# A change to a kernel

A Trainium2 kernel in raw Bass for eight cores. Each change is traced through the code before it is run; then its result is given, and at the end why.

## The inputs

From the reference program:

~~~python
kernel_name = 'mk_vit_tower_cls_d2_tok_img512_r4_559c61'
~~~

The reference program's inputs, by name, type and shape, before any split over the cores:

~~~text
x: float32 [8, 32, 32, 29]
cls_tok: float32 [1, 1, 128]
L0_tok_W: float32 [29, 128]
L0_attn_Wq: float32 [128, 512]
L0_attn_Wk: float32 [128, 512]
L0_attn_Wv: float32 [128, 1024]
L0_attn_Wo: float32 [1024, 128]
L0_attn_bo: float32 [128]
L0_attn_gamma: float32 [128]
L0_attn_beta: float32 [128]
L0_ffn_W_q: float32 [128, 1024]
L0_ffn_keys: float32 [8, 64, 2, 64]
L0_ffn_down_embed: float32 [16384, 128]
L0_ffn_up_embed: float32 [16384, 128]
L1_attn_kernel: float32 [3, 128, 128]
L1_ffn_r_w1: float32 [128, 32]
L1_ffn_r_b1: float32 [32]
L1_ffn_r_w2: float32 [32, 3]
L1_ffn_r_b2: float32 [3]
L1_ffn_wq0: float32 [128, 128]
L1_ffn_wk0: float32 [128, 128]
L1_ffn_wv0: float32 [128, 128]
L1_ffn_wo0: float32 [128, 128]
L1_ffn_wq1: float32 [128, 128]
L1_ffn_wk1: float32 [128, 64]
L1_ffn_wv1: float32 [128, 64]
L1_ffn_wo1: float32 [128, 128]
L1_ffn_wq2: float32 [128, 128]
L1_ffn_wk2: float32 [128, 16]
L1_ffn_wv2: float32 [128, 16]
L1_ffn_wo2: float32 [128, 128]
~~~

## The kernel

This version passes the check below. Parts that the changes do not touch are left out, as marked.

~~~python
import math
from contextlib import ExitStack
import numpy as np
import concourse.bass as bass
from concourse import mybir
FP32 = mybir.dt.float32
I32 = mybir.dt.int32
FR = mybir.dt.float32r
ALU = mybir.AluOpType
ACT = mybir.ActivationFunctionType
AX = mybir.AxisListType.X
CORES = 8
IMAGES = 2
SEQ = 1025
F = 29
D = 128
H0, K0 = 8, 64
NE_HEADS, NKEYS, DKEY, TOPK = 8, 64, 64, 16
# ... lines 19 to 21 left out
T = 114
NT = 9
SP = T * NT
CH = 342
NC = SP // CH
LAST = SEQ - (NT - 1) * T
BANK = 512
RUN = [TOPK // (i + 1) for i in range(TOPK)]
START = [sum(RUN[:i]) for i in range(TOPK)]
NCAND = sum(RUN)
SINGLES = next(i for i in range(TOPK) if RUN[i] == 1)
REMOVED = -3.0e38
UNITS = H0 * NT
# ... lines 35 to 38 left out
LN_EPS = 1e-5
# ... lines 40 to 66 left out
STAGED = 3
# ... lines 68 to 93 left out
def look_steps(slot):
    return [(lt, step) for lt in range(LOOKS_IN) for step in range(len(LOOK_AT)) if tile_slot(lt) + LOOK_AT[step] == slot]
def pool_steps(slot):
    return [(lt, step) for step in (3, 2, 0, 1) for lt in range(LOOKS_IN) if tile_slot(lt) + POOL_AT[step] == slot]
# ... lines 98 to 104 stand in the diff
        for p, slots in enumerate(OWN_KEYS):
            if s in slots[:NC]:
                jobs.append((s, 0, "k", p + 1, slots.index(s)))
            if s == slots[NC]:
                jobs.append((s, 0, "q", p + 1, 0))
# ... lines 110 to 127 left out
        for kind, slots in (("e", OWN_WEIGHTS_T), ("u", OWN_EXPERTS), ("y", OWN_TOKENS)):
            if s in slots:
                jobs.append((s, 2, kind, 0, slots.index(s)))
        jobs += [(s, 2, "s", 0, 2 * lt + side) for lt in range(LOOKS_IN + 1) for side in range(2)
                 if s == tile_slot(lt) + 3 * side]
# ... lines 133 to 138 stand in the diff
def shift(stage, n):
    return [("shift", 2 * (stage // NC) + n, stage % NC)] if stage < STAGES2 else []
# ... lines 141 to 174 left out
def jobs_at(slot, place):
    return [i for i, job in enumerate(JOBS) if job[:2] == (slot, place)]
def is_pair(job):
    return job[2] in "kq"
def pairs_before(i):
    return sum(is_pair(job) for job in JOBS[:i])
def projections_before(i):
    return sum(job[2] in "kqv" for job in JOBS[:i])
def job_of(kind, n, c):
    return next(i for i in range(len(JOBS)) if JOBS[i][2:] == (kind, n, c))
def moves_of(i):
# ... lines 186 to 194 stand in the diff
    with ctx:
        def sb(name, shape, dt=FP32):
            return ctx.enter_context(nc.sbuf_tensor(name, shape, dt))
        def signal(name):
            return ctx.enter_context(nc.semaphore(name))
        ps = ctx.enter_context(nc.psum_tensor("ps", [128, 8 * BANK], FP32))
        def banks(first, n, p, w):
            return ps[0:p, first * BANK:(first + n) * BANK].rearrange("p (n w) -> p n w", n=n)[:, :, 0:w]
        ident = sb("ident", [128, 128])
        sum_row = sb("sum_row", [128, 128])
        marks = sb("marks", [128, 3, 2, K1])
        mark = sb("mark", [128, 3])
        q_sign = sb("q_sign", [128, 1])
        k_sign = sb("k_sign", [128, 1])
        ones1 = sb("ones1", [1, 128])
        rank_i = sb("rank_i", [T, NT], I32)
        rank = sb("rank", [T, NT])
        base_ = sb("base", [128, NT, D])
        base = base_[0:T, :, :]
        w_tok = sb("w_tok", [F, D])
        w_k0 = sb("w_k0", [D, H0 * K0])
        w_q0 = sb("w_q0", [D, H0 * K0])
        w_vo = sb("w_vo", [D, H0, D])
        w_o0 = sb("w_o0", [D, H0, D])
        bo_t = sb("bo_t", [T, D])
# ... lines 220 to 241 left out
        xin = sb("xin", [T, NT, F])
        h = sb("h", [T, NT, D])
        h_new = sb("h_new", [T, NT, D])
        xn = sb("xn", [T, NT, D])
        xnT = sb("xnT", [D, SP])
        y = sb("y", [T, NT, D])
        stats = sb("stats", [T, NT, 6])
# ... lines 249 to 255 left out
        ring = rings[:, 0:2 * SP].rearrange("p (r w) -> p r w", r=2)
        mask_rows = rings[:, 2 * SP:].rearrange("p (r w) -> p r w", r=3)
        def mrow(u):
            return mask_rows[:, u % 3, 2 * (u // 3):2 * (u // 3) + SEQ]
        def first_key(g):
            return mask_rows[:, :, 2 * H0 * g:2 * H0 * (g + 1)].rearrange("p j (h a) -> p j h a", a=2)[:, :, :, 0]
        first_over = sb("first_over", [T, 3, H0])
        first_T = sb("first_T", [H0, CH])
# ... lines 264 to 269 stand in the diff
        small = sb("small", [128, 64])
        token_sums = sb("token_sums", [128, 2, 3])
# ... lines 272 to 284 left out
        k_all, o = place("k_all", 0, [128, H0, SP], FR)
        v_all, o = place("v_all", o, [KEYS, H0, KT, D])
        q_high, o = place("q_high", o, [128, 4, CH], FR)
        q_rest, o = place("q_rest", o, [128, 4, CH], FR)
# ... lines 289 to 294 stand in the diff
        k1T = big[:, SP:2 * SP]
        w_qT = big[:, 0:D]
        v1 = big[0:T, 2 * SP:2 * SP + NT * D].rearrange("p (t n) -> p t n", t=NT)
        o = 2 * SP + NT * D
        pt1 = big[0:T, o:o + 2 * SP].rearrange("p (r k q) -> p r k q", r=2, k=NT)
# ... lines 300 to 318 left out
        best = sb("best", [T, 2, NE_HEADS, TOPK])
        look_sum = sb("look_sum", [T, 2, NE_HEADS])
# ... lines 321 to 332 stand in the diff
        dve_setup = signal("dve_setup")
        setup_ps = signal("setup_ps")
# ... lines 335 to 341 stand in the diff
        tok_ready = signal("tok_ready")
        tok_read = signal("tok_read")
        STAGES = ("first", "lookup", "second", "argmin", "last")
        xn_ready = [signal(f"xn_ready_{stage_}") for stage_ in STAGES]
        xnT_ps = [signal(f"xnT_ps_{stage_}") for stage_ in STAGES]
        xnT_ready = [signal(f"xnT_ready_{stage_}") for stage_ in STAGES]
        job_ps = signal("job_ps")
        high_done = signal("high_done")
        rest_done = signal("rest_done")
        moved = [signal(f"moved_{n}") for n in range(STAGED)]
        fuse_ps = signal("fuse_ps")
        fuse_sb = signal("fuse_sb")
# ... lines 354 to 441 left out
        look_ready = signal("look_ready")
# ... lines 443 to 474 stand in the diff
            for s in range(2):
# ... lines 476 to 484 left out
            for t, v in ((gamma_t, gamma), (beta_t, beta)):
                load_late(t[:], bass.AP(v.tensor, 0, [[0, T], [1, D]]))
# ... lines 487 to 489 left out
            load_late(rw2[:], r_w2)
# ... lines 491 to 497 stand in the diff
                    sp.wait_ge(score_ps, 2 * PHASE + 6 * (pair - 4) + 6)
                for j, rows in enumerate((low, high)):
                    to = (2 * pair % H0 + j, slice(CH * c, CH * (c + 1)))
                    move(i, k_all[low, to[0], to[1]], pair_high, rows)
                    move(i, k_all[high, to[0], to[1]], pair_rest, rows)
            def move_queries(i, pair):
                if pair >= 2:
                    sp.wait_ge(score_ps, 6 * (pair - 1))
                for j, rows in enumerate((low, high)):
# ... lines 507 to 513 stand in the diff
                    move_keys(i, pair, c)
                if kind == "q":
                    move_queries(i, pair)
            def load_routes():
                sp.wait_ge(routes_free, 1)
                for i, nkv in enumerate(KV_OPTS):
                    sp.dma_start(w_all[:, i, 0:D], wq[i]).then_inc(routes_loaded, 16)
# ... lines 521 to 527 left out
            def finish():
                for c in range(NC):
                    first, end = 3 * c, min(3 * c + 3, NT - 1)
                    sp.wait_ge(ring_read, through_ring("out", c, 0))
                    sp.dma_start(out[T * first:T * end, :].rearrange("(t p) d -> p t d", p=T),
                                 y[:, first:end, :]).then_inc(stored, 16)
                sp.dma_start(out[T * (NT - 1):SEQ, :], y[0:LAST, NT - 1, :]).then_inc(stored, 16)
            load_routes()
            finish()
            sp.wait_ge(stored, 16 * (NC + 1))
# ... lines 538 to 552 stand in the diff
                                    pattern=[[-32, 4], [0, 32]], channel_multiplier=1)
            for n, (first, width) in enumerate(((2 * K1, K1), (K1, K1), (3 * K1, 2))):
                nc.gpsimd.affine_select(out=marks[:, n, :, 0:width], in_=marks[:, n, :, 0:width],
                                        compare_op=ALU.not_equal, fill=1.0, base=-first,
                                        pattern=[[-64, 2], [-1, width]], channel_multiplier=1)
            nc.gpsimd.iota(rank_i[:], pattern=[[-T, NT]], base=RANK0,
                           channel_multiplier=-1).then_inc(pool_setup, 1)
            done = [0]
            def link(ins):
                done[0] += 1
                ins.then_inc(pool_seq, 1)
                pool.wait_ge(pool_seq, done[0])
            def candidates(n, parts=(0, 1)):
# ... lines 566 to 575 left out
                if 1 in parts:
                    w = TOPK - SINGLES
                    nc.gpsimd.tensor_tensor(sums[:, :, START[SINGLES]:NCAND], sx[:, :, SINGLES:TOPK],
                                            sy[:, :, 0:1].broadcast_to([T, NE_HEADS, w]),
                                            ALU.add).then_inc(cand_ready, 1)
# ... lines 581 to 634 left out
            nc.gpsimd.memset(p1ring[:, :, SEQ:SP], 0.0).then_inc(p1_pads, 1)
# ... lines 636 to 639 left out
            for k in range(2):
                pool.wait_ge(rs_part, k + 1)
                nc.gpsimd.partition_all_reduce(small[0:T, 4 + k:5 + k], small[0:T, 2 + k:3 + k], T,
                                               bass.bass_isa.ReduceOp.max).then_inc(rs_all, 1)
        @block.scalar
# ... lines 645 to 653 stand in the diff
                nc.scalar.activation(xnT[:, 0:last_].rearrange("p (c w) -> p c w", c=NC - 1), banks(0, NC - 1, D, CH),
                                     ACT.Copy, accum_out=token_sums[:, n, 0:1]).then_inc(xnT_ready[k], 1)
                nc.scalar.activation(xnT[:, last_:SEQ], ps[:, (NC - 1) * BANK:(NC - 1) * BANK + SEQ - last_],
# ... lines 657 to 664 stand in the diff
                    act.wait_ge(top_ready, n - 1)
                copy(sims[:, n % 2, :], ps[0:T, 7 * BANK:8 * BANK]).then_inc(sim_sb, 1)
# ... lines 667 to 669 left out
            def look_hidden(g):
                act.wait_ge(hexp_ps, g + 1)
                tiles = hexp[:, g // NC, 3 * (g % NC):3 * (g % NC) + 3, :]
                copy(tiles.rearrange("p t c -> p (t c)"),
                     ps[0:T, 7 * BANK:7 * BANK + 3 * NCAND]).then_inc(hidden_sb, 1)
            def look_tokens(g):
                act.wait_ge(tokens_ps, NC + g + 1)
                c = g % NC
                copy(xnT_look[:, CH * c:CH * (c + 1)], ps[:, 7 * BANK:7 * BANK + CH]).then_inc(tokens_sb, 1)
# ... lines 679 to 681 left out
            def weights_T(n):
                act.wait_ge(wexpT_ps, n)
                copy(wexpT.rearrange("p (c w) -> p c w", c=NC), banks(3, 3, NCAND, CH)).then_inc(wexpT_sb, 1)
            def stream():
# ... lines 686 to 695 left out
                def high_part(i):
# ... lines 697 to 709 left out
                    if kind == "t":
                        act.wait_ge(tokens_ps, c + 1)
                        copy(xnT_peer[:, CH * c:CH * (c + 1)], ps[:, 7 * BANK:7 * BANK + CH]).then_inc(tokens_sb, 1)
# ... lines 713 to 724 left out
                    if kind == "y":
                        act.wait_ge(xnT_ps[2], c + 1)
                        copy(xnT[:, CH * c:CH * (c + 1)], ps[:, 7 * BANK:7 * BANK + CH]).then_inc(xnT_ready[2], 1)
                        return
                    if kind == "w":
                        act.wait_ge(setup_ps, c + 1)
                        half = 4 * 2 * DKEY
                        dst = (look_qT[:, 0:half], look_qT[:, half:2 * half], look_keysT, w_down[:],
                               w_sim[:, 0:BANK], w_sim[:, BANK:2 * BANK])[c]
                        copy(dst, ps[:, 7 * BANK:7 * BANK + dst.shape[1]]).then_inc(setup_sb, 1)
                        return
                    act.wait_ge(job_ps, projections_before(i) + 1)
                    bank = ps[:, job_bank(i) * BANK:(job_bank(i) + 1) * BANK]
                    if kind == "v":
                        if n >= H0:
                            act.wait_ge(pv_done, 2 * H0 + n - H0 + 1)
# ... lines 741 to 752 stand in the diff
                        act.wait_ge(score_ps, s + 1)
                        if s >= 2:
                            act.wait_ge(masked, s - 1)
                        copy(ring[:, s % 2, :].rearrange("p (c w) -> p c w", c=NC),
                             banks(0, 3, T, CH)).then_inc(score_sb, 1)
# ... lines 758 to 766 left out
                    if (s - 8) % 3 == 0 and 0 <= c < ALL_CHUNKS:
# ... lines 768 to 770 left out
                        copy(oT[:, c % 2, :], ps[:, 6 * BANK:6 * BANK + CH]).then_inc(oT_ready, 1)
# ... lines 772 to 831 left out
            def routed_setup():
# ... lines 833 to 836 left out
                for i, (kind, g, c) in enumerate(BUILDS):
# ... lines 838 to 842 left out
                    if kind == "q":
                        copy(dst, src).then_inc(build_high, 1)
# ... lines 845 to 847 left out
            def result_chunk(gc):
                g, c = gc // NC, gc % NC
                act.wait_ge(pv3_quad, (gc + 1) * NT)
                copy(o2T[:, g, CH * c:CH * (c + 1)], ps[:, 6 * BANK:6 * BANK + CH]).then_inc(o3_sb, 1)
            def routed_attention():
                for m in range(QUADS + 1):
                    if m < QUADS:
                        kk = LAST if m % NT == NT - 1 else T
                        for n in (2 * m, 2 * m + 1):
                            act.wait_ge(s3_ps, n + 1)
                            if n >= 4:
                                act.wait_ge(pv3_quad, n // 2 - 1)
                            nc.scalar.activation(p2[0:kk, n % 4, :, :], banks(pair_banks("score", n, 0), 2, kk, CH),
# ... lines 861 to 875 stand in the diff
            gelu(1)
            weights_T(1)
            act.wait_ge(q1_ps, 4)
            copy(w_qT, ps[:, 7 * BANK:7 * BANK + D]).then_inc(q1_act, 1)
            summed_T(3, 0)
            nc.scalar.activation(small[0:1, 62:63], ones1[:, 0:1], ACT.Exp)
            routed_setup()
# ... lines 883 to 901 stand in the diff
                link(last)
            RSTD_STEPS = 12
# ... lines 904 to 907 left out
            def rstd_step(step, eps, first=0, end=NT):
                r, a, c, v = (rst[:, i, first:end] for i in range(4))
                if step == 0:
                    for t in range(first, end):
                        last = nc.vector.bn_aggr(mv[:, t, :], stats[:, t, :])
                    return last
                if step == 1:
                    return nc.vector.tensor_scalar_add(v, mv[:, first:end, 1], eps)
                if step == 2:
                    return nc.vector.tensor_scalar(r.bitcast(I32), v.bitcast(I32), -0.5, 1597463007.0,
                                                   ALU.mult, ALU.add)
                if step % 3 == 0:
                    return nc.vector.tensor_tensor(a, r, r, ALU.mult)
                if step % 3 == 1:
                    return nc.vector.scalar_tensor_tensor(c, a, -0.5, v, ALU.mult, ALU.mult)
                return nc.vector.scalar_tensor_tensor(r, c, 1.5, r, ALU.add, ALU.mult)
# ... lines 924 to 926 left out
            def rstd_of(src, eps):
                stats_of(src)
                rstd(eps)
            def normalise(dst, src, first=0, end=NT):
                for t in range(first, end):
                    last = nc.vector.tensor_scalar(dst[:, t, :], src[:, t, :], mv[:, t, 0:1],
                                                   rst[:, 0, t:t + 1], ALU.subtract, ALU.mult)
                return last
            def over_tiles(v):
                return v[:].rearrange("p (a n) -> p a n", a=1).broadcast_to([T, NT, D])
            def wide(v):
                return v[:].rearrange("p (c j) d -> p c (j d)", c=NC)
# ... lines 939 to 999 left out
            def post_step(g, k):
# ... lines 1001 to 1006 left out
                if k == 0:
# ... lines 1008 to 1015 left out
                    nc.vector.tensor_tensor(tiles, ps[0:T, at:at + 3 * D], tiles,
                                            ALU.add).then_inc(first_added, 1)
# ... lines 1018 to 1034 left out
                elif k <= 29:
                    last = rstd_step(k - 18, LN_EPS, first, end)
                else:
                    normalise(sum_, res, first, end).then_inc(look_ready, 1)
                    return
# ... lines 1040 to 1055 stand in the diff
                        at = 3 * early % UNITS
                        dve.wait_ge(prob_ready, 3 * early + 3)
                        nc.vector.reciprocal(rrec[:, at:at + 3], rowsum[:, at:at + 3]).then_inc(over_sums_ready, 1)
                        if early % H0 == H0 - 1:
# ... lines 1060 to 1064 left out
                            nc.vector.tensor_tensor(first_over[:], first_key(g), over,
                                                    ALU.mult).then_inc(first_over_ready, 1)
# ... lines 1067 to 1339 left out
            def ring_step(kind, n, c):
# ... lines 1341 to 1348 left out
                elif kind == "shift":
                    part = slice(CH * c, CH * (c + 1))
# ... lines 1351 to 1354 left out
                elif kind == "sum":
                    over = small[0:T, 20:20 + 3 * 4]
                    nc.vector.reciprocal(over, bank[0:T, 0:3 * 4]).then_inc(ring_read, 1)
# ... lines 1358 to 1361 left out
                elif kind == "norm":
                    part = (slice(None), n // NC, slice(CH * (n % NC), CH * (n % NC + 1)))
                    nc.vector.tensor_tensor(o2T[part], o2T[part], bank[:, 0:CH], ALU.mult).then_inc(ring_read, 1)
                else:
# ... lines 1366 to 1382 stand in the diff
            expert_weights(2)
            both_cases()
            dve.wait_ge(eout_ps, 1)
            link(nc.vector.tensor_tensor(wide(h_new), banks(3, 3, T, 3 * D), wide(h_new), ALU.add))
            rstd_of(h_new, LN_EPS)
            dve.wait_ge(tokens_ps, NC + GROUPS)
            normalise(xn, h_new).then_inc(xn_ready[3], 1)
            add_attended()
            dve.wait_ge(xnT_ps[3], 1)
            normalise(xn, h).then_inc(xn_ready[4], 1)
            routed_setup()
        @block.tensor
        def _(pe_):
            def mm(out_, lhsT, rhs, start=True, stop=True):
                return nc.tensor.matmul(out_, lhsT, rhs, start=start, stop=stop)
# ... lines 1398 to 1426 left out
            def tokens_T(src, width, first=0):
                for t in range(NT):
                    at = (first + t // 3) * BANK + (t % 3) * T
                    last = nc.tensor.transpose(ps[0:width, at:at + T], src[:, t, :], ident[0:T, 0:T])
                return last
            def by_token(first, xT_, rhs):
                for t in range(NT):
                    at = (first + t // 3) * BANK + (t % 3) * D
                    last = mm(ps[0:T, at:at + D], xT_[:, T * t:T * (t + 1)], rhs)
                return last
# ... lines 1437 to 1450 stand in the diff
                   w_sim[:, side * BANK:(side + 1) * BANK]).then_inc(sim_ps, 1)
            def expert_output(n):
                pe_.wait_ge(wexp_ready, n + 1)
                tokens_T(wexp[:, n, :, :], NCAND, 3).then_inc(wexpT_ps, 1)
# ... lines 1455 to 1462 stand in the diff
                    dst = ps[:, first + n * D:first + (n + 1) * D]
                    if c < 2:
                        last = nc.tensor.transpose(dst, w_vo[:, hh, :], ident[:])
# ... lines 1466 to 1468 left out
            def stream():
# ... lines 1470 to 1519 left out
                def job(i):
# ... lines 1521 to 1550 left out
                    bank = ps[:, job_bank(i) * BANK:(job_bank(i) + 1) * BANK]
                    if kind == "v":
                        if (n, c) == (0, 0):
                            pe_.wait_ge(fuse_sb, 4)
                        src = xnT_peer if n >= H0 else xnT
                        for t in range(3 * c, min(3 * c + 3, KT)):
# ... lines 1557 to 1566 stand in the diff
                    last.then_inc(job_ps, 1)
                def first_values(n):
# ... lines 1569 to 1576 left out
                def first_keys_T(g):
# ... lines 1578 to 1581 left out
                    for j in range(3):
                        at = 5 * BANK + T * j
                        last = nc.tensor.transpose(ps[0:H0, at:at + T], first_over[:, j, :], ident[0:T, 0:T])
                    last.then_inc(first_T_ps, 1)
                def first_keys(g):
# ... lines 1587 to 1589 left out
                    for j in range(3):
                        at = first_bank(g) * BANK + D * j
# ... lines 1592 to 1599 stand in the diff
                        image, c_, head = block_of(s // 3)
                        r = s % 3
# ... lines 1602 to 1617 left out
                    if 0 <= cc < ALL_CHUNKS:
                        image, c_, head = block_of(cc)
                        if j == 0:
# ... lines 1621 to 1623 left out
                            if c_ == 0:
                                last_v = job_of("v", H0 * image + head, NC - 1)
                                pe_.wait_ge(high_done, projections_before(last_v) + 1)
# ... lines 1627 to 1632 left out
                    for i in jobs_at(s, 1):
                        job(i)
# ... lines 1635 to 1640 stand in the diff
                            at = (3 + kt // 4) * BANK + (kt % 4) * T
                            last = nc.tensor.transpose(ps[:, at:at + T], mrow(u)[:, 1 + KEYS * kt:1 + KEYS * (kt + 1)],
                                                       ident[0:T, 0:T])
# ... lines 1644 to 1822 left out
            def routed_attention():
                for item in PLAN:
# ... lines 1825 to 1827 left out
                        pair_scores(item[1])
                    elif item[0] == "values":
# ... lines 1830 to 1845 stand in the diff
            routed_attention()
_INS = ['x', 'cls_tok', 'L0_tok_W', 'L0_attn_Wq', 'L0_attn_Wk', 'L0_attn_Wv', 'L0_attn_Wo', 'L0_attn_bo',
# ... lines 1848 to 1872 left out
    last = a[19:]
# ... lines 1874 to 1879 left out
~~~

## The check

Each version is built for the chip and then run in the instruction-level simulator with its race detector on. The run must end, and the outputs must be finite and agree with the reference within bounds. A version can fail by a data race, a semaphore race, a deadlock, NaN or inf, wrong values, a read of memory that it has not written, or a refusal by the build. The simulator fills memory that was never written with NaN and refuses most reads of bytes that still belong to an earlier tile.

## Change 1, to the kernel above

~~~diff
--- before.py
+++ after.py
@@ -98,7 +98,8 @@
 def look_exps(slot):
     return [lt for lt in range(LOOKS_IN) if slot == tile_slot(lt) + 9]
 def lookahead_jobs():
-    jobs = [(-1, 0, "k", 0, c) for c in range(NC)] + [(-1, 0, "q", 0, 0)] + [(-1, 0, "m", 0, c) for c in range(4)]
+    jobs = [(-1, 0, "m", 0, c) for c in range(2)] + [(-1, 0, "q", 0, 0)] + [(-1, 0, "k", 0, c) for c in range(NC)]
+    jobs += [(-1, 0, "m", 0, c) for c in range(2, 4)]
     for s in range(STREAM + LAST_SLOTS):
         if s % 3 == 0 and 0 <= s // 3 - 3 < ALL_CHUNKS:
             jobs.append((s, 0, "o", 0, s // 3 - 3))
@@ -133,6 +134,8 @@
     return jobs
 JOBS = lookahead_jobs()
 FIRST_JOBS = sum(job[0] < 0 for job in JOBS)
+FIRST_BANKS = (6, 7, 6, 7, 0, 1, 6, 7)
+FIRST_PAIRS = 1 + NC
 def maxima(stage):
     p, c = stage // NC, stage % NC
     return [("max", g * NT + t, part) for g in (2 * p, 2 * p + 1) for t in range(3 * c, 3 * c + 3) for part in range(NC)]
@@ -186,9 +189,12 @@
     return 4 if JOBS[i][2] == "k" else 8
 def moved_through(i):
     n = pairs_before(i)
-    return 16 * sum(moves_of(k) for k in range(i + 1) if is_pair(JOBS[k]) and (n - pairs_before(k)) % STAGED == 0)
+    return 16 * sum(moves_of(k) for k in range(FIRST_JOBS, i + 1)
+                    if is_pair(JOBS[k]) and (n - pairs_before(k)) % STAGED == 0)
+def staged_at(i):
+    return pairs_before(i) % FIRST_PAIRS if i < FIRST_JOBS else (pairs_before(i) - FIRST_PAIRS) % STAGED
 def job_bank(i):
-    return i if i < FIRST_JOBS else 7
+    return FIRST_BANKS[i] if i < FIRST_JOBS else 7
 def vit_kernel(nc, x, cls_tok, W, Wq, Wk, Wv, Wo, bo, gamma, beta, W_q, keys, down, up, qkv,
                r_w1, r_b1, r_w2, r_b2, wq, wk, wv, wo, pe, out):
     ctx = ExitStack()
@@ -264,6 +270,7 @@
         first_token = sb("first_token", [D, H0, H0 + 1])
         first_value = sb("first_value", [H0, IMAGES, D])
         xinT = ring[0:F, 0, :]
+        xinT_peer = ring[0:F, 1, :]
         spare = xin[:].rearrange("p t f -> p (t f)")
         own_stats = spare[:, 0:6 * NT].rearrange("p (t n) -> p t n", t=NT)
         own_rst = spare[:, 6 * NT:10 * NT].rearrange("p (i t) -> p i t", i=4)
@@ -289,6 +296,9 @@
         pair_rest, o = place("pair_rest", o, [128, STAGED, CH], FR)
         pair_high = nc.alloc_sbuf_tensor_at("pair_high", [128, STAGED, CH], FR, offset=nc.lookup_mloc(base_).addr)
         pt_whole, o = place("pt_whole", o, [KEYS, 2, KT * CH])
+        pt_at = nc.lookup_mloc(pt_whole).addr
+        first_high = nc.alloc_sbuf_tensor_at("first_high", [128, FIRST_PAIRS, CH], FR, offset=pt_at)
+        first_rest = nc.alloc_sbuf_tensor_at("first_rest", [128, FIRST_PAIRS, CH], FR, offset=pt_at + 4 * FIRST_PAIRS * CH)
         xnT_peer, o = place("xnT_peer", o, [D, SP])
         w_vT = chosen[:, 0:H0 * D].rearrange("p (h n) -> p h n", h=H0)
         q1T = big[:, 0:SP]
@@ -321,12 +331,18 @@
         look_over = sb("look_over", [T, 2, NE_HEADS])
         wexp = sb("wexp", [T, IMAGES, NT, NCAND])
         hexp = sb("hexp", [T, IMAGES, NT, NCAND])
+        xin_peer = wexp[:, 0, :, :].rearrange("p t c -> p (t c)")[:, 0:NT * F].rearrange("p (t f) -> p t f", f=F)
         wexpT = stage[0:NCAND, 0:SP]
         value_sb = stage[0:T, 4 * NE_HEADS * NCAND:4 * NE_HEADS * NCAND + 3 * D].rearrange("p (j d) -> p j d", j=3)
         def prob_of(n):
             return prob[:, n % 4, :, :]
         max_high = sb("max_high", [T, UNITS], FR)
-        loaded = signal("loaded")
+        qk_loaded = signal("qk_loaded")
+        vo_loaded = signal("vo_loaded")
+        bo_loaded = signal("bo_loaded")
+        ident_ready = signal("ident_ready")
+        first_q_moved = signal("first_q_moved")
+        first_k_moved = signal("first_k_moved")
         cls_loaded = signal("cls_loaded")
         xin_zero = signal("xin_zero")
         pool_setup = signal("pool_setup")
@@ -335,7 +351,7 @@
         setup_sb = signal("setup_sb")
         tok_w_loaded = signal("tok_w_loaded")
         late_loaded = signal("late_loaded")
-        x_loaded = signal("x_loaded")
+        x_loaded = [[signal(f"x_loaded_{b}_{c}") for c in range(NC)] for b in range(IMAGES)]
         stored = signal("stored")
         xT_ps = signal("xT_ps")
         xT_ready = signal("xT_ready")
@@ -443,32 +459,35 @@
         tokens_ps = signal("tokens_ps")
         tokens_sb = signal("tokens_sb")
         hidden_sb = signal("hidden_sb")
-        NLOAD = [0]
         NLATE = [0]
         LOOKS = 2 * LOOKS_IN
         block = ctx.enter_context(nc.Block())
         @block.sync
         def _(sp):
-            sp.dma_start(base[:], pe.rearrange("(t p) d -> p t d", p=T)).then_inc(cls_loaded, 16)
             sp.dma_start(w_tok[:], W).then_inc(tok_w_loaded, 16)
             xs = x.rearrange("b h w f -> b (h w) f")
-            def load_image(b):
-                xb = xs[b, :, :]
-                sp.dma_start(xin[1:T, 0, :], xb[0:T - 1, :]).then_inc(x_loaded, 16)
-                sp.dma_start(xin[:, 1:NT - 1, :], xb[T - 1:T * (NT - 1) - 1, :]
-                             .rearrange("(t p) f -> p t f", p=T)).then_inc(x_loaded, 16)
-                sp.dma_start(xin[0:LAST, NT - 1, :], xb[T * (NT - 1) - 1:SEQ - 1, :]).then_inc(x_loaded, 16)
+            def load_image(b, dst):
+                rows = xs[b, :, :]
+                for c in range(NC):
+                    def part(p, end, j, j_end):
+                        first = CH * c + 3 * p + j - 1
+                        count = (end - p) * (j_end - j)
+                        sp.dma_start(dst[p:end, 3 * c + j:3 * c + j_end, :].rearrange("p j f -> p (j f)"),
+                                     rows[first:first + count, :].rearrange("(p j) f -> p (j f)", j=j_end - j)
+                                     ).then_inc(x_loaded[b][c], 16)
+                    part(int(c == 0), T - int(c == NC - 1), 0, 3)
+                    if c == 0:
+                        part(0, 1, 1, 3)
+                    if c == NC - 1:
+                        part(T - 1, T, 0, 2)
             sp.wait_ge(xin_zero, 1)
-            load_image(0)
-            sp.wait_ge(cls_loaded, 16)
+            load_image(0, xin)
+            sp.dma_start(base[1:T, 0, :], pe[1:T, :]).then_inc(cls_loaded, 16)
             sp.dma_start(base[0:1, 0, :], cls_tok[0, :, :]).then_inc(cls_loaded, 16)
-            def load(dst, src):
-                NLOAD[0] += 16
-                sp.dma_start(dst, src).then_inc(loaded, 16)
-            load(w_k0[:], Wk)
-            load(w_q0[:], Wq)
-            sp.wait_ge(xT_ps, 1)
-            load_image(1)
+            sp.dma_start(base[:, 1:NT, :], pe[T:SP, :].rearrange("(t p) d -> p t d", p=T)).then_inc(cls_loaded, 16)
+            sp.dma_start(w_q0[:], Wq).then_inc(qk_loaded, 16)
+            sp.dma_start(w_k0[:], Wk).then_inc(qk_loaded, 16)
+            load_image(1, xin_peer)
             def load_late(dst, src):
                 NLATE[0] += 16
                 sp.dma_start(dst, src).then_inc(late_loaded, 16)
@@ -491,7 +510,7 @@
             load_late(rb2[:], r_b2.rearrange("(a n) -> a n", a=1))
             low, high = slice(0, K0), slice(K0, 2 * K0)
             def move(i, dst, src, from_rows):
-                n = pairs_before(i) % STAGED
+                n = staged_at(i)
                 sp.dma_start(dst.bitcast(FP32), src[from_rows, n, :].bitcast(FP32)).then_inc(moved[n], 16)
             def move_keys(i, pair, c):
                 if pair >= 4:
@@ -507,7 +526,15 @@
                     for half in (low, high):
                         move(i, q_high[half, 2 * (pair % 2) + j, :], pair_high, rows)
                         move(i, q_rest[half, 2 * (pair % 2) + j, :], pair_rest, rows)
+            sp.wait_ge(rest_done, 1)
+            for j, rows in enumerate((low, high)):
+                for half in (low, high):
+                    for dst, src in ((q_high, first_high), (q_rest, first_rest)):
+                        sp.dma_start(dst[half, j, :].bitcast(FP32),
+                                     src[rows, 0, :].bitcast(FP32)).then_inc(first_q_moved, 16)
             for i, (_, _, kind, pair, c) in enumerate(JOBS):
+                if i < FIRST_JOBS:
+                    continue
                 if kind in "kq":
                     sp.wait_ge(rest_done, pairs_before(i) + 1)
                 if kind == "k":
@@ -538,15 +565,13 @@
         ROUTE_LOADS = 16 * len(KV_OPTS) * (1 + 3 * H1)
         @block.gpsimd
         def _(pool):
-            nc.gpsimd.memset(xin[:], 0.0).then_inc(xin_zero, 1)
+            nc.gpsimd.memset(xin[:], 0.0)
+            nc.gpsimd.memset(xin_peer, 0.0).then_inc(xin_zero, 1)
             nc.gpsimd.memset(marks[:], 0.0)
-            nc.gpsimd.memset(ident[:], 0.0)
             nc.gpsimd.memset(sum_row[:], 0.0)
             nc.gpsimd.memset(first_token[:], 0.0)
             nc.gpsimd.memset(ones1[:], 1.0).then_inc(pool_setup, 1)
             pool.wait_ge(pool_setup, 1)
-            nc.gpsimd.affine_select(out=ident[:], in_=ident[:], compare_op=ALU.not_equal, fill=1.0,
-                                    base=0, pattern=[[-1, 128]], channel_multiplier=1)
             nc.gpsimd.affine_select(out=sum_row[:].rearrange("p (j c) -> p j c", c=32),
                                     in_=sum_row[:].rearrange("p (j c) -> p j c", c=32),
                                     compare_op=ALU.not_equal, fill=1.0, base=-K1,
@@ -645,9 +670,10 @@
         def _(act):
             def copy(dst, src):
                 return nc.scalar.activation(dst, src, ACT.Copy)
-            def normed_T(k, dst, first):
-                act.wait_ge(xnT_ps[k], 1)
-                copy(dst[:].rearrange("p (c w) -> p c w", c=NC), banks(first, 3, D, CH)).then_inc(xnT_ready[k], 1)
+            def first_normed_T():
+                for c in range(NC):
+                    act.wait_ge(xnT_ps[0], c + 1)
+                    copy(xnT[:, CH * c:CH * (c + 1)], ps[:, c * BANK:c * BANK + CH]).then_inc(xnT_ready[0], 1)
             def summed_T(k, n):
                 act.wait_ge(xnT_ps[k], 1)
                 last_ = CH * (NC - 1)
@@ -657,8 +683,12 @@
                                      ACT.Copy, accum_out=token_sums[:, n, 1:2])
                 copy(xnT[:, SEQ:SP], ps[:, (NC - 1) * BANK + SEQ - last_:(NC - 1) * BANK + CH]).then_inc(xnT_ready[k], 1)
             def patches(n):
-                act.wait_ge(xT_ps, n)
-                copy(xinT.rearrange("p (c w) -> p c w", c=NC), banks(0, 3, F, CH)).then_inc(xT_ready, 1)
+                dst, first = ((xinT, 0), (xinT_peer, 3))[n]
+                for c in range(NC):
+                    act.wait_ge(xT_ps, NC * n + c + 1)
+                    copy(dst[:, CH * c:CH * (c + 1)].rearrange("f (p j) -> f j p", j=3),
+                         ps[0:F, (first + c) * BANK:(first + c) * BANK + CH].rearrange("f (j p) -> f j p", j=3)
+                         ).then_inc(xT_ready, 1)
             def sims_out(n):
                 act.wait_ge(sim_ps, n + 1)
                 if n >= 2:
@@ -741,12 +771,27 @@
                         tiles = v_all[:, n % H0, 3 * c:min(3 * c + 3, KT), :].rearrange("p t d -> p (t d)")
                         copy(tiles, bank[:, 0:tiles.shape[1]]).then_inc(high_done, 1)
                     else:
-                        staged = pairs_before(i)
-                        if staged >= STAGED:
-                            earlier = next(k for k in range(i) if is_pair(JOBS[k]) and pairs_before(k) == staged - STAGED)
-                            act.wait_ge(moved[staged % STAGED], moved_through(earlier))
-                        copy(pair_high[:, staged % STAGED, :], bank[:, 0:CH]).then_inc(high_done, 1)
-                for i in jobs_at(-1, 0):
+                        n_before = pairs_before(i) - STAGED
+                        if n_before >= FIRST_PAIRS:
+                            earlier = next(k for k in range(i) if is_pair(JOBS[k]) and pairs_before(k) == n_before)
+                            act.wait_ge(moved[staged_at(i)], moved_through(earlier))
+                        if pairs_before(i) == FIRST_PAIRS:
+                            act.wait_ge(tok_read, IMAGES * NC)
+                        dst = first_high if i < FIRST_JOBS else pair_high
+                        copy(dst[:, staged_at(i), :], bank[:, 0:CH]).then_inc(high_done, 1)
+                first_jobs = jobs_at(-1, 0)
+                for i in first_jobs[:2]:
+                    high_part(i)
+                first_normed_T()
+                for i in first_jobs[2:-2]:
+                    high_part(i)
+                act.wait_ge(rest_done, FIRST_PAIRS)
+                for j, rows in enumerate((slice(0, K0), slice(K0, 2 * K0))):
+                    for to, src in ((slice(0, K0), first_high), (slice(K0, 2 * K0), first_rest)):
+                        act.dma_start(k_all[to, j, :].bitcast(FP32),
+                                      src[rows, 1:1 + NC, :].rearrange("p c w -> p (c w)").bitcast(FP32)
+                                      ).then_inc(first_k_moved, 16)
+                for i in first_jobs[-2:]:
                     high_part(i)
                 for s in range(STREAM + LAST_SLOTS):
                     if s < STREAM:
@@ -861,15 +906,11 @@
                                                  ACT.Exp).then_inc(p3_ready, 1)
                     if m > 0 and m % NT == 0:
                         result_chunk(m // NT - 1)
-            def load(dst, src):
-                NLOAD[0] += 16
-                act.dma_start(dst, src).then_inc(loaded, 16)
-            load(w_vo[:], Wv.rearrange("m (h d) -> m h d", h=H0))
-            load(bo_t[:], bass.AP(bo.tensor, 0, [[0, T], [1, D]]))
-            load(w_o0[:], Wo.rearrange("(h d) n -> d h n", h=H0))
+            patches(0)
+            act.dma_start(w_vo[:], Wv.rearrange("m (h d) -> m h d", h=H0)).then_inc(vo_loaded, 16)
+            act.dma_start(w_o0[:], Wo.rearrange("(h d) n -> d h n", h=H0)).then_inc(vo_loaded, 16)
+            act.dma_start(bo_t[:], bass.AP(bo.tensor, 0, [[0, T], [1, D]])).then_inc(bo_loaded, 16)
             patches(1)
-            patches(2)
-            normed_T(0, xnT, 3)
             stream()
             second_projections()
             look_and_attend()
@@ -883,19 +924,32 @@
             routed_attention()
         @block.vector
         def _(dve):
-            dve.wait_ge(pool_setup, 2)
-            nc.vector.tensor_copy(rank[:], rank_i[:])
-            nc.vector.reduce_max(mark[:], marks[:].rearrange("p n j c -> p n (j c)"),
-                                 axis=AX).then_inc(dve_setup, 1)
-            dve.wait_ge(dve_setup, 1)
-            nc.vector.tensor_scalar(q_sign[:], mark[:, 0:1], -1.0, None, ALU.mult)
-            nc.vector.tensor_tensor(k_sign[:], mark[:, 2:3], mark[:, 1:2], ALU.subtract).then_inc(dve_setup, 1)
-            dve.wait_ge(dve_setup, 2)
             done = [0]
             def link(ins):
                 done[0] += 1
                 ins.then_inc(dve_seq, 1)
                 dve.wait_ge(dve_seq, done[0])
+            def mark_rows():
+                dve.wait_ge(pool_setup, 2)
+                nc.vector.tensor_copy(rank[:], rank_i[:])
+                nc.vector.reduce_max(mark[:], marks[:].rearrange("p n j c -> p n (j c)"),
+                                     axis=AX).then_inc(dve_setup, 1)
+                dve.wait_ge(dve_setup, 1)
+                nc.vector.tensor_scalar(q_sign[:], mark[:, 0:1], -1.0, None, ALU.mult)
+                nc.vector.tensor_tensor(k_sign[:], mark[:, 2:3], mark[:, 1:2], ALU.subtract).then_inc(dve_setup, 1)
+                dve.wait_ge(dve_setup, 2)
+            def identity():
+                steps, turned, equal = xnT[:, 0:32], xnT[:, 32:64], xnT[:, 64:96]
+                nc.vector.memset(ident[:], 0.0)
+                link(nc.vector.memset(steps[:, 0:1], 0.0))
+                for w in (1, 2, 4, 8, 16):
+                    link(nc.vector.tensor_scalar(steps[:, w:2 * w], steps[:, 0:w], float(w), None, ALU.add))
+                link(nc.vector.transpose(turned, steps))
+                link(nc.vector.tensor_tensor(equal, steps, turned, ALU.is_equal))
+                for n in range(4):
+                    rows = slice(32 * n, 32 * n + 32)
+                    last = nc.vector.tensor_copy(ident[rows, rows], equal[rows, :])
+                last.then_inc(ident_ready, 1)
             def stats_of(src):
                 for t in range(NT):
                     last = nc.vector.bn_stats(stats[:, t, :], src[:, t, :])
@@ -1040,16 +1094,22 @@
                 post_done[g] = counted(last)
             post_done = [0] * GROUPS
             def stream():
-                dve.wait_ge(loaded, NLOAD[0])
-                nc.vector.tensor_tensor(y[:], xn[:], over_tiles(bo_t), ALU.add)
                 def rest(i):
-                    n = pairs_before(i) % STAGED
+                    n = staged_at(i)
+                    rest_, high = (first_rest, first_high) if i < FIRST_JOBS else (pair_rest, pair_high)
                     dve.wait_ge(high_done, projections_before(i) + 1)
-                    nc.vector.tensor_tensor(pair_rest[:, n, :], ps[:, job_bank(i) * BANK:job_bank(i) * BANK + CH],
-                                            pair_high[:, n, :].bitcast(FP32), ALU.subtract).then_inc(rest_done, 1)
+                    nc.vector.tensor_tensor(rest_[:, n, :], ps[:, job_bank(i) * BANK:job_bank(i) * BANK + CH],
+                                            high[:, n, :].bitcast(FP32), ALU.subtract).then_inc(rest_done, 1)
                 for i in jobs_at(-1, 0):
                     if is_pair(JOBS[i]):
                         rest(i)
+                dve.wait_ge(bo_loaded, 16)
+                dve.wait_ge(xn_ready[0], NC)
+                nc.vector.tensor_tensor(y[:], xn[:], over_tiles(bo_t), ALU.add)
+                for c in range(NC):
+                    first_tokens(h_new, 1, c)
+                dve.wait_ge(tok_read, 2 * NC)
+                mark_rows()
                 for s in range(STREAM + LAST_SLOTS):
                     early = s // 3 - 2
                     if s % 3 == 0 and 0 <= early < ALL_CHUNKS:
@@ -1366,17 +1426,28 @@
                     tiles = (slice(None), slice(3 * n, 3 * n + 3), slice(None))
                     nc.vector.tensor_tensor(y[tiles].rearrange("p t d -> p (t d)"), bank[0:T, 0:3 * D],
                                             h[tiles].rearrange("p t d -> p (t d)"), ALU.add).then_inc(ring_read, 1)
-            def first_tokens(dst, n):
-                dve.wait_ge(tok_ready, n)
-                nc.vector.tensor_tensor(wide(dst), banks(0, 3, T, 3 * D), wide(base), ALU.add).then_inc(tok_read, 1)
-                dve.wait_ge(tok_read, n)
-            dve.wait_ge(cls_loaded, 32)
-            first_tokens(h, 1)
-            rstd_of(h, LN_EPS)
-            normalise(xn, h).then_inc(xn_ready[0], 1)
-            first_tokens(h_new, 2)
-            dve.wait_ge(xn_ready[0], 1)
-            dve.wait_ge(xnT_ps[0], 1)
+            def first_tokens(dst, n, c):
+                dve.wait_ge(tok_ready, NC * n + c + 1)
+                tiles = (slice(None), slice(3 * c, 3 * c + 3), slice(None))
+                nc.vector.tensor_tensor(dst[tiles].rearrange("p t d -> p (t d)"),
+                                        ps[0:T, (3 + c) * BANK:(3 + c) * BANK + 3 * D],
+                                        base[tiles].rearrange("p t d -> p (t d)"), ALU.add).then_inc(tok_read, 1)
+            def first_norm():
+                for c in range(NC):
+                    first_tokens(h, 0, c)
+                    dve.wait_ge(tok_read, c + 1)
+                    for t in range(3 * c, 3 * c + 3):
+                        last = nc.vector.bn_stats(stats[:, t, :], h[:, t, :])
+                    link(last)
+                    last = rstd_step(0, LN_EPS, 3 * c, 3 * c + 3)
+                link(last)
+                for step in range(1, RSTD_STEPS):
+                    link(rstd_step(step, LN_EPS))
+                for c in range(NC):
+                    normalise(xn, h, 3 * c, 3 * c + 3).then_inc(xn_ready[0], 1)
+            identity()
+            dve.wait_ge(cls_loaded, 48)
+            first_norm()
             stream()
             last_post_steps()
             look_and_attend()
@@ -1437,14 +1508,34 @@
             def normed_T(k, first):
                 pe_.wait_ge(xn_ready[k], 1)
                 tokens_T(xn, D, first).then_inc(xnT_ps[k], 1)
-                pe_.wait_ge(xnT_ready[k], 1 if k == 0 else 2)
+                pe_.wait_ge(xnT_ready[k], 2)
+            def patches_T(n):
+                src, first = ((xin, 0), (xin_peer, 3))[n]
+                for c in range(NC):
+                    pe_.wait_ge(x_loaded[n][c], 16 if c == 1 else 32)
+                    if n == 1:
+                        pe_.wait_ge(tok_read, c + 1)
+                    for j in range(3):
+                        at = (first + c) * BANK + T * j
+                        last = nc.tensor.transpose(ps[0:F, at:at + T], src[:, 3 * c + j, :], ident[0:T, 0:T])
+                    last.then_inc(xT_ps, 1)
             def patches(n):
-                pe_.wait_ge(x_loaded, 48)
-                pe_.sem_clear(x_loaded)
-                tokens_T(xin, F).then_inc(xT_ps, 1)
-                pe_.wait_ge(xT_ready, n)
+                src = (xinT, xinT_peer)[n]
                 pe_.wait_ge(tok_w_loaded, 16)
-                by_token(0, xinT, w_tok[:]).then_inc(tok_ready, 1)
+                for c in range(NC):
+                    pe_.wait_ge(xT_ready, NC * n + c + 1)
+                    for j in range(3):
+                        t = 3 * c + j
+                        at = (3 + c) * BANK + D * j
+                        last = mm(ps[0:T, at:at + D], src[:, T * t:T * (t + 1)], w_tok[:])
+                    last.then_inc(tok_ready, 1)
+            def first_normed_T():
+                for c in range(NC):
+                    pe_.wait_ge(xn_ready[0], c + 1)
+                    for j in range(3):
+                        at = c * BANK + T * j
+                        last = nc.tensor.transpose(ps[:, at:at + T], xn[:, 3 * c + j, :], ident[0:T, 0:T])
+                    last.then_inc(xnT_ps[0], 1)
             def similarities(n):
                 t, side = n // 2 % NT, n % 2
                 mm(ps[0:T, 7 * BANK:8 * BANK], xnT_look[:, T * t:T * (t + 1)],
@@ -1455,8 +1546,11 @@
                 pe_.wait_ge(wexpT_sb, n)
                 by_token(3, wexpT, w_up[:]).then_inc(eout_ps, 1)
             def fuse_weights(i, c):
-                if c == 2:
+                if c == 0:
+                    pe_.wait_ge(vo_loaded, 32)
+                if c >= 2:
                     pe_.wait_ge(fuse_sb, 2)
+                    pe_.wait_ge(rest_done, c - 1)
                 first = job_bank(i) * BANK
                 for n in range(4):
                     hh = 4 * (c % 2) + n
@@ -1557,10 +1651,18 @@
                             last = mm(bank[:, t % 3 * D:(t % 3 + 1) * D], src[:, 1 + KEYS * t:1 + KEYS * (t + 1)],
                                       w_vo[:, n % H0, :])
                     elif kind == "k":
+                        if i < FIRST_JOBS:
+                            pe_.wait_ge(xnT_ready[0], c + 1)
+                        if i < FIRST_JOBS and c == 0:
+                            pe_.wait_ge(fuse_sb, 2)
                         p = n % 4
                         src = xnT_peer if n >= 4 else xnT
                         last = mm(bank[:, 0:CH], w_k0[:, 2 * K0 * p:2 * K0 * (p + 1)], src[:, CH * c:CH * (c + 1)])
                     else:
+                        if i < FIRST_JOBS:
+                            pe_.wait_ge(qk_loaded, 32)
+                            pe_.wait_ge(fuse_sb, 1)
+                            pe_.wait_ge(xnT_ready[0], 1)
                         image, c, head = block_of(2 * n)
                         src = xnT_peer if image else xnT
                         last = mm(bank[:, 0:CH], w_q0[:, K0 * head:K0 * (head + 2)], src[:, CH * c:CH * (c + 1)])
@@ -1592,8 +1694,20 @@
                         last = mm(ps[0:T, at:at + D], first_T[:, T * j:T * (j + 1)], first_value[:, g // NC, :])
                     last.then_inc(first_ps, 1)
                 def wait_moved(i):
-                    pe_.wait_ge(moved[pairs_before(i) % STAGED], moved_through(i))
-                for i in jobs_at(-1, 0):
+                    if i >= FIRST_JOBS:
+                        pe_.wait_ge(moved[staged_at(i)], moved_through(i))
+                    elif JOBS[i][2] == "q":
+                        pe_.wait_ge(first_q_moved, 16 * moves_of(i))
+                    else:
+                        pe_.wait_ge(first_k_moved, 16 * 4)
+                first_jobs = jobs_at(-1, 0)
+                for i in first_jobs[:2]:
+                    job(i)
+                first_normed_T()
+                for i in first_jobs[2:-2]:
+                    job(i)
+                patches(1)
+                for i in first_jobs[-2:]:
                     job(i)
                 for s in range(STREAM + LAST_SLOTS):
                     if s < STREAM:
@@ -1635,6 +1749,8 @@
                     u = s - 2
                     if 0 <= u < STREAM:
                         pe_.wait_ge(prob_ready, u + 1)
+                        if u == 0:
+                            pe_.wait_ge(tok_read, 2 * NC)
                         if u >= 1:
                             pe_.wait_ge(probT_sb, u)
                         for kt in range(KT):
@@ -1830,16 +1946,14 @@
                         values(item[1])
                     else:
                         ring_item(*item)
-            pe_.wait_ge(pool_setup, 2)
-            patches(1)
-            pe_.wait_ge(tok_read, 1)
-            patches(2)
-            normed_T(0, 3)
-            pe_.wait_ge(tok_read, 2)
-            pe_.wait_ge(loaded, NLOAD[0])
+            pe_.wait_ge(ident_ready, 1)
+            patches_T(0)
+            patches(0)
+            patches_T(1)
             stream()
             second_projections()
             look_and_attend()
+            pe_.wait_ge(pool_setup, 2)
             expert_output(1)
             row_sums()
             routed_setup()
~~~

### Trace

1. Hunks in order.
- `lookahead_jobs`: the first jobs become m0, m1, q, k0, k1, k2, m2, m3.
- `FIRST_BANKS` gives them PSUM banks 6, 7, 6, 7, 0, 1, 6, 7. `FIRST_PAIRS` is 4.
- `moved_through`, `staged_at`: first pairs leave the three-slot ring and the `moved` counts.
- New views: `xinT_peer` in ring row 1, `xin_peer` in `wexp`, `first_high` and `first_rest` over `pt_whole`.
- Semaphores: `loaded` is split, `x_loaded` is per image and chunk, and `ident_ready`, `first_q_moved`, `first_k_moved` are added.
- SP: image loads in a 3-tokens-per-partition layout, `base` in three disjoint DMAs, first query moves.
- Pool: second memset, no `ident`.
- ACT: chunked patches and normed copies, first key DMAs, later weight loads.
- DVE: `identity`, `mark_rows` moved, chunked `first_norm`, second image's tokens inside `stream`.
- PE: `patches_T`, chunked `patches`, `first_normed_T`, per-job waits, a `tok_read` wait at u = 0, `pool_setup` wait moved late.

2. Image loads: are all 1024 rows placed once?
- c=0: `part(1,114,0,3)` has first = 3-1 = 2, count 339, rows 2..340. `part(0,1,1,3)` gives rows 0..1.
- c=1: first = 341, count 342, rows 341..682.
- c=2: `part(0,113,0,3)` has first = 683, count 339, rows 683..1021. `part(113,114,0,2)` has first 1022, count 2, rows 1022..1023.

The rows are complete. Increments are 32, 16, 32, matching `16 if c == 1 else 32`. Token 0 and token 1025 keep the memset zero. `xin_zero` sits on the second memset; each Q7 core is strict FIFO, so its completion on all cores covers the first.

3. Is the token order restored? Partition p of tile 3c+j holds token 342c+3p+j. The transpose puts it at bank column 114j+p. ACT reads `f (j p) -> f j p` and writes `f (p j) -> f j p`, column 3p+j. The result is natural order, so `src[:, T*t:T*(t+1)]` matches `base` and `h`.

4. Space of the views. `NCAND` = 16+8+5+4+3+2+2+2+8 = 50, so `wexp[:,0]` has 450 floats, and 9*29 = 261 fit. `first_high` is 4*342*4 = 5472 bytes and `first_rest` starts 5472 bytes on, for 10944 in all. `pt_whole` has two rows of KT*342 floats. If KT is 8 (its line is left out), row 0 is exactly 10944 bytes.

5. `identity`. Column 0 is 0. w=1 writes column 1, w=2 columns 2..3, up to w=16 writing 16..31, each linked. The 32x32 block transpose gives p mod 32, and `is_equal` yields the per-block diagonal. Four copies place the blocks on `ident`'s diagonal, with `ident_ready` on the last of a FIFO engine. The first `ident` memset is followed by linked ops, so it has finished. Scratch in `xnT` is rewritten by ACT only after `xnT_ps`, which follows PE's wait on `ident_ready`. Two-input operands start on the same partition.

6. PSUM banks at startup.
- `patches_T(0)` fills banks 0..2 and ACT reads each after `xT_ps` c+1. `patches(0)` writes 3..5 after `xT_ready` c+1.
- DVE reads 3+c after `tok_ready` c+1 and raises `tok_read`. `patches_T(1)` reuses bank 3+c after `tok_read` c+1.
- ACT reads it and raises `xT_ready` to 4..6. `patches(1)` writes it after 3+c+1, and DVE reads at `tok_ready` 4..6.
- `first_normed_T` writes 0..2 after PE itself saw `xT_ready` 3.

Every reuse has its wait.

7. First jobs. q in bank 6 waits `fuse_sb` 1 (m0 read). k0 in bank 7 waits `fuse_sb` 2. k1 in bank 0 waits `xnT_ready` 2, and chunk 0's copy was increment 1. k2 in bank 1 waits 3, and chunk 1's copy was increment 2. m2 in bank 6 waits `rest_done` 1 (q's final reader), and m3 in bank 7 waits 2 (k0's). q reads chunk 0 of `xnT`, ready at 1.

8. Is there a cycle?
- PE: patches_T(0), patches(0), patches_T(1), m0, m1, first_normed_T, q, k0..k2, patches(1), m2, m3.
- ACT: patches(0), patches(1), m0, m1, normed copies, q, k0..k2, wait `rest_done` 4, DMAs, m2, m3.
- DVE: identity, first_norm, rests 1..4, `y`, second tokens, `mark_rows`.

ACT's patches(1) needs `xT_ps` 4..6 from PE's patches_T(1), which needs `tok_read` 1..3 from first_norm. DVE's rests need k2's `high_done`, which is upstream of patches(1). m3's copy needs nothing later. No cycle appears.

9. `first_norm`: bn_stats waits `tok_read` c+1 and is linked before bn_aggr; the last bn_aggr is linked and steps 1..11 are each linked. `xn_ready[0]` reaches 3. The removed wait on `xnT_ps[0]` protected `xn`; DVE now passes q's `high_done`, which follows PE's whole `first_normed_T`.

10. Staged moves. q is pair 0, slot 0; keys take slots 1..3. The q DMAs number 2*2*2 = 8, awaited as 16*8. The key DMAs number 4, awaited as 64; `src[rows, 1:4, :]` gives 1026 columns, with high rows to the low half and rest rows to the high half, as `move_keys` did. Pair 4: n_before = 1 < 4, no move wait, slot 0. Pair 7: n_before = 4, the earlier pair is pair 4, slot 0, and the sum starts at `FIRST_JOBS`. That agrees with SP's skipped first jobs.

11. Does `pair_high` over `base` race with the second image's reads? The first writer is pair 4, behind `act.wait_ge(tok_read, IMAGES * NC)` = 6, the last `base` read. That wait closes it.

12. Does pt row 0 get overwritten before the first DMAs have read it? Scores at s=0 need q and k; `wait_moved` waits for all of both, though its call lines are left out. Probability copies at u=0 come after those on PE, so they are ordered if the scores wait as before. The same waits imply `rest_done` 4, so score banks 0..2 are free. Banks 3 and up at u=0 wait `tok_read` 6.

13. `xinT_peer` in ring row 1: ACT rewrites it at s=1 after `score_ps` 2, which PE issues after patches(1). `xin_peer` is read before `xT_ps` 6; `wexp`'s writers come after the second tokens.

14. Split loads: m0 waits `vo_loaded` 32 for both weights, q waits `qk_loaded` 32 ahead of the keys, `y` waits `bo_loaded`. `cls_loaded` 48 matches three DMAs over disjoint parts of `base`, so the removed 16-wait is not missed.

15. The moved `pool_setup` wait: which readers lose the edge? `marks` and `rank_i` are read after DVE's own wait in `mark_rows`. `sum_row` belongs after PE's late wait by `row_sums`. `first_token`, zeroed by Pool, is filled and used in left-out lines of the stream; if its filler is DVE after `mark_rows`, or waits on DVE's slot work, the order holds. A filler on ACT in slot 0 would not have it. This stays open. Some late loads are likewise in left-out lines.

16. Weighing: no printed line yields a fault. The riskiest new access is `first_high`/`first_rest` over pt row 0, closed by PE's `first_k_moved` and `first_q_moved` waits; after it comes `pair_high` over `base`, closed by the `tok_read` 6 wait. The remaining exposure is an unordered Pool memset of `first_token` or an unseen alias, either of which would be a data race. The forecast is a pass.

Verdict before the run: it passes the check (chance of passing: 73 in 100).

### Result

The version passed the check. It also gave the right result on a Trainium2 chip.

## Why change 1 passed

A near version failed with a data race:

~~~text
RaceCondition: Single-core race (core 0)
WRITE(pair_high_55) without proper synchronization with prior op READ(base) which is DVE instruction #60, but this WRITE is only synchronized with DVE instructions through #58.
Prior Instruction I-3530 : DVE TensorTensor wait:S[tok_ready]>=4 out=[dt.float32@h_new_set:[[1152, 114], [1, 384]]] in=[dt.float32@ps_set+1536:[[4096, 114], [1, 384]], dt.float32@base_set:[[1152, 114], [1, 384]]] op=AluOpType.add  update:S[tok_read]++1
[cut]
~~~

From that version to this one:

~~~diff
--- before.py
+++ after.py
@@ -776,4 +776,6 @@
                             earlier = next(k for k in range(i) if is_pair(JOBS[k]) and pairs_before(k) == n_before)
                             act.wait_ge(moved[staged_at(i)], moved_through(earlier))
+                        if pairs_before(i) == FIRST_PAIRS:
+                            act.wait_ge(tok_read, IMAGES * NC)
                         dst = first_high if i < FIRST_JOBS else pair_high
                         copy(dst[:, staged_at(i), :], bank[:, 0:CH]).then_inc(high_done, 1)
~~~

`pair_high` is allocated at the address of `base_`, and `base` is still live after the first jobs. This change moves the second image's token sums into DVE's `stream`, after the four `rest` calls and the sum into `y`. PE's `patches(1)` raises `tok_ready` without waiting for DVE's reads, so PE and ACT can run ahead. The first write of `pair_high` is pair 4, and its `n_before` is 1, so the `moved` wait is skipped. Only `act.wait_ge(tok_read, IMAGES * NC)`, which is 6, remains. Each `first_tokens` chunk adds one after reading `base`: three for the first image and three for the second. Six therefore means the last `base` read has completed.

The near version lacks exactly those two lines. Its message names the pair: WRITE of `pair_high_55` against READ of `base` by DVE #60, the `h_new` add waiting on `tok_ready` at 4, with order known only through #58. Before the change, `first_tokens(h_new, 2)` stood ahead of `stream`, and PE's `pe_.wait_ge(tok_read, 2)` ahead of its first jobs held back every staged copy. The aliasing comes from the code, and the need for an ordering wait from the message.

The trace in hindsight. Step 11 decided it: it named pair 4 as the first `pair_high` write over `base` and closed it with the `tok_read` wait of 6, the very line the near version lacks. Step 10 supplied the needed fact that pair 4 has `n_before` 1 and no move wait. The last step ranked this access second, behind `first_high` and `first_rest` over `pt_whole`. Steps 12 and 15 rested partly on left-out lines (the calls of `wait_moved`, the filler of `first_token`, the late loads), and step 4 on an assumed KT of 8. The pass shows that the detector found no race there, but not which line orders them. The chip result was also right.

To carry over. When a buffer's last read is moved later in one engine's stream, find every tensor placed at that buffer's address and check that its first writer on another engine is ordered after the last of those reads, as by a wait for their final count.
